# A change to a kernel

A Trainium2 kernel in Tile for eight cores. Each change is traced through the code before it is run; then its result is given, and at the end why.

## The inputs

From the reference program:

~~~python
kernel_name = 'mk_xattn_ffn_d1_seqx_r8_6ff82c'
~~~

The reference program's inputs, by name, type and shape, before any split over the cores:

~~~text
x: bfloat16 [16, 256, 128]
ctx_1024: bfloat16 [16, 1601, 128]
L0_xattn_wq: bfloat16 [128, 128]
L0_xattn_bq: bfloat16 [128]
L0_xattn_wk: bfloat16 [128, 128]
L0_xattn_bk: bfloat16 [128]
L0_xattn_wv: bfloat16 [128, 128]
L0_xattn_bv: bfloat16 [128]
L0_xattn_wo: bfloat16 [128, 128]
L0_xattn_bo: bfloat16 [128]
L0_ffn_gate_w: bfloat16 [32, 128]
L0_ffn_gate_bias: bfloat16 [32]
L0_ffn_w_gate: bfloat16 [32, 64, 128]
L0_ffn_w_up: bfloat16 [32, 64, 128]
L0_ffn_w_down: bfloat16 [32, 128, 64]
L0_ffn_sh_gate: bfloat16 [128, 128]
L0_ffn_sh_up: bfloat16 [128, 128]
L0_ffn_sh_down: bfloat16 [128, 128]
~~~

## The kernel

This version passes the check below.

~~~python
import math
from collections import deque
from concourse import mybir, bass
import concourse.tile as tile
BF = mybir.dt.bfloat16
F32 = mybir.dt.float32
AF = mybir.ActivationFunctionType
OP = mybir.AluOpType
AX = mybir.AxisListType
ENG = mybir.EngineType
D = 128
NK = 1601
NKT = 13
KP = 1664
E = 32
NU = 17
BATCH = 2
NQ = 128
SHARD = ("core_a", "core_b", "hbm")
def input_shard_spec():
    return {"x": (SHARD, None, None), "ctx_1024": (SHARD, None, None)}
def kernel(tc, ins, outs):
    nc = tc.nc
    x, ctx = ins["x"], ins["ctx_1024"]
    SC = 1.0 / math.sqrt(8.0)
    LIMIT = 64.0
    with (
        tc.sbuf_pool(name="const", bufs=1) as cp,
        tc.sbuf_pool(name="work", bufs=2) as wp,
        tc.sbuf_pool(name="pp", bufs=10) as ppool,
        tc.sbuf_pool(name="lp", bufs=5) as lp,
        tc.tile_pool(name="dp", bufs=1, space=bass.MemoryType.DRAM) as dp,
        tc.psum_pool(name="pe", bufs=2) as pe_pool,
        tc.psum_pool(name="pacc", bufs=1) as pa,
        tc.psum_pool(name="pmm", bufs=3) as pm,
    ):
        def mm_tile(shape, dt=F32):
            return pm.tile(shape, dt, name="mm", tag="mm")
        keep = tc.keep_in_program_order
        xin = cp.tile([128, 4, 128], BF, name="xin")
        xv = x[:, :, :].rearrange("b (t p) d -> p (b t) d", p=128)
        wqkv = cp.tile([128, 3, 128], BF, name="wqkv")
        ctxT = cp.tile([128, 2, KP], BF, name="ctxT")
        bqk = cp.tile([128, 2], BF, name="bqk")
        warm = cp.tile([128, 1], F32, name="warm")
        mhalf = cp.tile([128, 4], F32, name="mhalf")
        idf = cp.tile([128, 128], F32, name="idf")
        idb = cp.tile([128, 128], BF, name="idb")
        nc.sync.dma_start(out=xin[:, 0:2, :], in_=xv[:, 0:2, :])
        nc.scalar.dma_start(out=wqkv[:, 0, :], in_=ins["L0_xattn_wk"][:, :])
        nc.scalar.dma_start(out=wqkv[:, 1, :], in_=ins["L0_xattn_wq"][:, :])
        nc.scalar.dma_start(out=wqkv[:, 2, :], in_=ins["L0_xattn_wv"][:, :])
        nc.scalar.dma_start(out=xin[:, 2:4, :], in_=xv[:, 2:4, :])
        nc.gpsimd.memset(idf[:], 0.0)
        nc.gpsimd.affine_select(
            out=idf[:], in_=idf[:], pattern=[[-1, 128]], compare_op=OP.not_equal,
            fill=1.0, base=0, channel_multiplier=1)
        nc.gpsimd.memset(mhalf[:], -0.5)
        nc.gpsimd.dma_start(out=bqk[:, 1:2], in_=ins["L0_xattn_bk"][:].unsqueeze(1))
        nc.gpsimd.dma_start(out=bqk[:, 0:1], in_=ins["L0_xattn_bq"][:].unsqueeze(1))
        nc.vector.memset(warm[:], 0.0)
        nc.scalar.activation(out=warm[:], in_=warm[:], func=AF.Exp)
        keep(nc.vector.tensor_copy(idb[:], idf[:]))
        mask = cp.tile([128, 8], F32, name="mask")
        keep(nc.vector.tensor_reduce(
            out=mask[:], in_=idf[:].rearrange("p (j s d) -> p s j d", j=2, s=8), op=OP.add, axis=AX.XY))
        maskb = cp.tile([128, 8], BF, name="maskb")
        keep(nc.vector.tensor_copy(maskb[:], mask[:]))
        headsel = cp.tile([128, 16], F32, name="headsel")
        keep(nc.vector.tensor_reduce(
            out=headsel[:], in_=idf[:].rearrange("p (h d) -> p h d", d=8), op=OP.add, axis=AX.X))
        ones = cp.tile([128, 128], BF, name="ones")
        nc.vector.memset(ones[:], 1.0)
        for b, c0, c1 in ((0, 0, 512), (0, 512, 1600), (1, 0, 800), (1, 800, 1600)):
            nc.sync.dma_start_transpose(out=ctxT[:, b, c0:c1], in_=ctx[b, c0:c1, :])
        bvb = cp.tile([128, 128], BF, name="bvb")
        nc.gpsimd.dma_start(out=bvb[:], in_=ins["L0_xattn_bv"][:].unsqueeze(0).to_broadcast([128, 128]))
        nc.gpsimd.dma_start(out=ctxT[:, :, 1600:1601], in_=ctx[:, 1600:1601, :].rearrange("b s d -> d b s"))
        vx = cp.tile([128, 2, NKT, 16, 32], BF, name="vx")
        nc.vector.memset(vx[:, 0, 0:4].rearrange("p t h f -> p (t h f)").bitcast(F32), 0.0)
        for a in range(2):
            nc.vector.memset(vx[:, 0, 0:4, 8 * a:8 * a + 8, 16 * a + 8], 1.0)
        def fill_vx():
            for b, t0, t1 in ((0, 4, 8), (0, 8, 13), (1, 0, 6), (1, 6, 13)):
                keep(nc.gpsimd.memset(vx[:, b, t0:t1].rearrange("p t h f -> p (t h f)").bitcast(F32), 0.0))
                for a in range(2):
                    keep(nc.gpsimd.memset(vx[:, b, t0:t1, 8 * a:8 * a + 8, 16 * a + 8], 1.0))
        bob = cp.tile([128, 128], BF, name="bob")
        nc.sync.dma_start(out=bob[:], in_=ins["L0_xattn_bo"][:].unsqueeze(0).to_broadcast([128, 128]))
        gbb = cp.tile([128, E], BF, name="gbb")
        nc.sync.dma_start(out=gbb[:], in_=ins["L0_ffn_gate_bias"][:].unsqueeze(0).to_broadcast([128, E]))
        won = cp.tile([128, 128], BF, name="won")
        nc.sync.dma_start(out=won[:], in_=ins["L0_xattn_wo"][:, :])
        gwT = cp.tile([128, E], BF, name="gwT")
        wgT = cp.tile([128, NU, 128], BF, name="wgT")
        wuT = cp.tile([128, NU, 128], BF, name="wuT")
        wdT = cp.tile([128, NU, 128], BF, name="wdT")
        wdn = cp.tile([128, E, 64], BF, name="wdn")
        nc.sync.dma_start(out=wdn[:], in_=ins["L0_ffn_w_down"][:, :, :].rearrange("e h i -> h e i"))
        nc.sync.dma_start_transpose(out=gwT[:], in_=ins["L0_ffn_gate_w"][:, :])
        nc.sync.dma_start_transpose(
            out=wgT[:, 0:16, :].rearrange("p a b -> p (a b)"),
            in_=ins["L0_ffn_w_gate"][:, :, :].rearrange("e i h -> (e i) h"))
        nc.sync.dma_start_transpose(
            out=wuT[:, 0:16, :].rearrange("p a b -> p (a b)"),
            in_=ins["L0_ffn_w_up"][:, :, :].rearrange("e i h -> (e i) h"))
        nc.sync.dma_start_transpose(out=wgT[:, 16, :], in_=ins["L0_ffn_sh_gate"][:, :])
        nc.sync.dma_start_transpose(out=wuT[:, 16, :], in_=ins["L0_ffn_sh_up"][:, :])
        nc.sync.dma_start_transpose(out=wdT[:, 16, :], in_=ins["L0_ffn_sh_down"][:, :])
        nc.sync.dma_start_transpose(out=wdT[:, 0:16, :], in_=wdn[:].rearrange("p e i -> p (e i)"))
        bqkf = cp.tile([128, 2], F32, name="bqkf")
        sel = cp.tile([128, E, 64], BF, name="sel")
        tiny = cp.tile([128, E], F32, name="tiny")
        cTz = cp.tile([128, 128], BF, name="cTz")
        gwf = cp.tile([128, E], F32, name="gwf")
        gbh = cp.tile([128, E], F32, name="gbh")
        woT = cp.tile([128, 128], F32, name="woT")
        xres = cp.tile([128, 4, 128], F32, name="xres")
        def late_consts():
            keep(nc.gpsimd.memset(slow[:].rearrange("p b t q -> p (b t q)"), 0.0))
            keep(nc.gpsimd.tensor_copy(out=sel[:], in_=idf[:, 0:E].unsqueeze(2).to_broadcast([128, E, 64])))
            keep(nc.gpsimd.iota(tiny[:], pattern=[[1, E]], base=0, channel_multiplier=0,
                           allow_small_or_imprecise_dtypes=True))
            nc.gpsimd.tensor_scalar(tiny[:], tiny[:], -1e-30, 0.0, op0=OP.mult, op1=OP.add)
            keep(nc.gpsimd.memset(cTz[:], 0.0))
            keep(nc.gpsimd.tensor_scalar(gbh[:], gbb[:], 0.5, None, op0=OP.add))
            keep(nc.gpsimd.tensor_copy(out=gwf[:], in_=gwT[:]))
            wt = mm_tile([128, 128], BF)
            nc.tensor.transpose(wt[:], won[:], idb[:])
            nc.vector.tensor_copy(woT[:], wt[:])
            keep(nc.gpsimd.tensor_tensor(out=xres[:], in0=xin[:],
                                         in1=bob[:].unsqueeze(1).to_broadcast([128, 4, 128]), op=OP.add))
        def layernorm(src, n, dst, keep=lambda i: i, sfx=""):
            st = wp.tile([128, n, 6], F32, name="st", tag="st")
            mv = wp.tile([128, n, 2], F32, name="mv", tag="mv")
            ve = wp.tile([128, n], F32, name="ve", tag="ve")
            rs = wp.tile([128, n], F32, name="rs", tag="rs")
            for t in range(n):
                keep(nc.vector.bn_stats(out=st[:, t, :], in_=src[:, t, :]))
            for t in range(n):
                keep(nc.vector.bn_aggr(out=mv[:, t, :], in_=st[:, t, :]))
            keep(nc.vector.tensor_scalar(ve[:], mv[:, :, 1], 1e-5, None, op0=OP.add))
            keep(nc.gpsimd.tensor_tensor(out=rs[:], in0=ve[:], in1=mhalf[:, 0:n], op=OP.pow))
            for t in range(n):
                nc.vector.tensor_scalar(dst[:, t, :], src[:, t, :], mv[:, t, 0:1], rs[:, t:t + 1],
                                        op0=OP.subtract, op1=OP.mult)
        kT = cp.tile([128, 2, KP], BF, name="kT")
        wT = cp.tile([128, 3, 128], BF, name="wT")
        qp = cp.tile([128, 2, 2, 8, NQ], BF, name="qp")
        xns = [cp.tile([128, 2, 128], BF, name=f"xn{b}") for b in range(2)]
        C = 66
        def proj_w(i):
            w = mm_tile([128, 128], BF)
            nc.tensor.transpose(w[:], wqkv[:, i, :], idb[:])
            if i == 2:
                nc.scalar.activation(out=wT[:, i, :], in_=w[:], func=AF.Copy)
            else:
                keep(nc.vector.tensor_copy(wT[:, i, :], w[:]))
        def q_transpose(b, t):
            xt = mm_tile([128, NQ], BF)
            nc.tensor.transpose(xt[:], xns[b][:, t, :], idb[:])
            xnT = wp.tile([128, NQ], BF, name="xnT", tag="xnT")
            nc.vector.tensor_copy(xnT[:], xt[:])
            return xnT
        def q_matmul(xnT):
            q = mm_tile([128, NQ])
            nc.tensor.matmul(q[:], lhsT=wT[:, 1, :], rhs=xnT[:], start=True, stop=True)
            return q
        kab = cp.tile([128, 2, 4], F32, name="kab")
        qab = cp.tile([128, 4], F32, name="qab")
        kmx = cp.tile([128, 2], F32, name="kmx")
        okf = cp.tile([128, 7], F32, name="okf")
        okg = cp.tile([128, 1], F32, name="okg")
        unsafe = cp.tile([1, 1], mybir.dt.int32, name="unsafe")
        slow = cp.tile([128, 2, 2, 2 * NQ], F32, name="slow")
        def q_heads(b, t, q):
            qs = wp.tile([128, NQ], BF, name="qs", tag="qs")
            nc.vector.tensor_scalar(qs[:], q[:], bqkf[:, 0:1], SC, op0=OP.add, op1=OP.mult)
            if b == 0 and t == 0:
                for s in range(8):
                    nc.vector.tensor_scalar(qp[:, b, t, s, :], qs[:], mask[:, s:s + 1], None, op0=OP.mult)
                    if s == 3:
                        q_abs(0, qs)
                        bound(0, 0, kab[:, 0, 0:1])
                return
            nc.gpsimd.tensor_tensor(
                out=qp[:, b, t], in0=qs[:].unsqueeze(1).to_broadcast([128, 8, NQ]),
                in1=maskb[:].unsqueeze(2).to_broadcast([128, 8, NQ]), op=OP.mult)
            q_abs(2 * b + t, qs)
        def k_abs(b, i, c0, c1):
            keep(nc.vector.tensor_reduce(out=kab[:, b, i:i + 1], in_=kT[:, b, c0:c1], op=OP.max, axis=AX.X,
                                         apply_absolute_value=True))
        def q_abs(ci, qs):
            keep(nc.vector.tensor_reduce(out=qab[:, ci:ci + 1], in_=qs[:], op=OP.max, axis=AX.X,
                                         apply_absolute_value=True))
        def bound(i, ci, ka):
            ab = wp.tile([128, 16], BF, name="ab", tag="ab")
            keep(nc.vector.tensor_scalar(ab[:], headsel[:], qab[:, ci:ci + 1], ka, op0=OP.mult, op1=OP.mult))
            bd = mm_tile([128, 16])
            nc.tensor.matmul(bd[:], lhsT=ones[:], rhs=ab[:], start=True, stop=True)
            bs = wp.tile([128, 16], F32, name="bs", tag="bs")
            keep(nc.vector.tensor_scalar(bs[:], bd[:], LIMIT, None, op0=OP.is_le, op1=OP.min,
                                         accum_out=okf[:, i:i + 1]))
        def proj_k(b, c0, c1):
            k = mm_tile([128, 512])
            nc.tensor.matmul(k[:, 0:c1 - c0], lhsT=wT[:, 0, :], rhs=ctxT[:, b, c0:c1], start=True, stop=True)
            nc.vector.tensor_scalar(kT[:, b, c0:c1], k[:, 0:c1 - c0], bqkf[:, 1:2], None, op0=OP.add)
        def proj_v(b, t0, t1):
            v = mm_tile([128, 4, 128])
            for t in range(t0, t1):
                kw = min(128, NK - t * 128)
                nc.tensor.matmul(v[0:kw, t - t0, :], lhsT=ctxT[:, b, t * 128:t * 128 + kw], rhs=wT[:, 2, :],
                                 start=True, stop=True)
            kw = min(128, NK - t0 * 128)
            for a in range(2):
                nc.vector.tensor_tensor(
                    out=vx[0:kw, b, t0:t1, 8 * a:8 * a + 8, 16 * a:16 * a + 8],
                    in0=v[0:kw, 0:t1 - t0, 64 * a:64 * a + 64].rearrange("p t (s d) -> p t s d", d=8),
                    in1=bvb[0:kw, 64 * a:64 * a + 64].rearrange("p (s d) -> p s d", d=8)
                        .unsqueeze(1).to_broadcast([kw, t1 - t0, 8, 8]),
                    op=OP.add)
        def project():
            proj_k(0, 128, 512)
            k_abs(0, 1, 128, 512)
            yield 3 * C, 1
            bound(1, 0, kab[:, 0, 1:2])
            yield 10, 1
            proj_v(0, 0, 4)
            yield 4 * C, 0
            proj_k(0, 512, 1024)
            k_abs(0, 2, 512, 1024)
            yield 4 * C, 1
            bound(2, 0, kab[:, 0, 2:3])
            yield 10, 0
            proj_v(0, 4, 8)
            yield 4 * C, 0
            proj_k(0, 1024, 1536)
            yield 4 * C, 0
            proj_v(0, 8, 12)
            yield 4 * C, 0
            proj_k(0, 1536, NK)
            k_abs(0, 3, 1024, NK)
            nc.vector.tensor_reduce(out=kmx[:, 0:1], in_=kab[:, 0, :], op=OP.max, axis=AX.X)
            proj_v(0, 12, 13)
            yield 2 * C, 1
            bound(3, 0, kab[:, 0, 3:4])
            yield 10, 0
            late_consts()
            yield C, 0
            for b, t in ((0, 1), (1, 0), (1, 1)):
                layernorm(xin[:, 2 * b + t:2 * b + t + 1, :], 1, xns[b][:, t:t + 1, :], keep)
                yield 0, 4
                xnT = q_transpose(b, t)
                yield C, 1
                q = q_matmul(xnT)
                q_heads(b, t, q)
                yield C, 2
                if b == 1:
                    bound(5 + t, 2 + t, kmx[:, 1:2])
                    yield 10, 1
                if (b, t) == (0, 1):
                    bound(4, 1, kmx[:, 0:1])
                    yield 10, 1
                    for c in range(4):
                        proj_k(1, 512 * c, min(NK, 512 * c + 512))
                        k_abs(1, c, 512 * c, min(NK, 512 * c + 512))
                        if c == 3:
                            nc.vector.tensor_reduce(out=kmx[:, 1:2], in_=kab[:, 1, :], op=OP.max, axis=AX.X)
                        yield 4 * C, 2
                        proj_v(1, 4 * c, min(NKT, 4 * c + 4))
                        yield 4 * C, 2
        def pv(acc, started, b, items):
            for (t, r, pt) in sorted(items, key=lambda it: it[1]):
                kw = min(128, NK - t * 128)
                for jj in range(2):
                    for j in range(4):
                        nc.tensor.matmul(
                            acc[32 * j:32 * j + 32, r * NQ:(r + 1) * NQ],
                            lhsT=vx[0:kw, b, t, 8 * jj + 4 * r + j, :],
                            rhs=pt[0:kw, jj, j * NQ:(j + 1) * NQ],
                            start=j not in started, stop=(t == NKT - 1 and jj == 1 and r == 1),
                            skip_group_check=True, tile_position=(0, 32 * j))
                        started.add(j)
        def load_flag():
            nc.vector.tensor_reduce(out=okg[:], in_=okf[:], op=OP.min, axis=AX.X)
            nc.vector.tensor_scalar(unsafe[:], okg[0:1, :], -1.0, 1.0, op0=OP.mult, op1=OP.add)
            return nc.values_load(unsafe[:], min_val=0, max_val=1)
        def safe_softmax():
            for b in range(2):
                nc.vector.tensor_copy(kT[:, b, NK:KP], kT[:, b, 0:KP - NK])
                nc.gpsimd.affine_select(
                    out=vx[:, b, NKT - 1], in_=vx[:, b, NKT - 1], pattern=[[0, 16], [0, 32]], compare_op=OP.is_ge,
                    fill=0.0, base=NK - 1 - (NKT - 1) * 128, channel_multiplier=-1)
            one16 = cp.tile([16, 128], F32, name="one16")
            nc.vector.memset(one16[:], 1.0)
            qst = cp.tile([128, 8, NQ], BF, name="qst")
            kst = cp.tile([128, 128], BF, name="kst")
            vst = cp.tile([128, 16, 32], BF, name="vst")
            mrun = cp.tile([128, 16, NQ], F32, name="mrun")
            mq = cp.tile([128, 16], F32, name="mq")
            mT = cp.tile([16, NQ], F32, name="mT")
            diag = cp.tile([16, 16, NQ], F32, name="diag")
            sacc = cp.tile([128, 2 * NQ], F32, name="sacc")
            pts = cp.tile([128, 512], BF, name="pts")
            def energy(i, shift):
                r, jj = i // 2, i % 2
                e = mm_tile([128, 512])
                nc.tensor.matmul(e[:], lhsT=kst[64 * jj:64 * jj + 64, :],
                                 rhs=qst[64 * jj:64 * jj + 64, 4 * r:4 * r + 4, :], start=True, stop=not shift,
                                 tile_position=(64 * jj, 0))
                if shift:
                    nc.tensor.matmul(e[:], lhsT=one16[:],
                                     rhs=diag[:, 8 * jj + 4 * r:8 * jj + 4 * r + 4, :].rearrange("p h q -> p (h q)"),
                                     start=False, stop=True)
                return e
            with tc.For_i(0, 2) as bi:
                with tc.For_i(0, 2) as qi:
                    nc.vector.tensor_copy(qst[:], qp[:, bass.ds(bi, 1), bass.ds(qi, 1)].rearrange(
                        "p a c s q -> p (a c s) q"))
                    nc.vector.memset(mrun[:], -3.0e38)
                    nc.vector.memset(sacc[:], 0.0)
                    with tc.For_i(0, NKT) as t:
                        nc.vector.tensor_copy(kst[:], kT[:, bass.ds(bi, 1), bass.ds(t * 128, 128)].rearrange(
                            "p a k -> p (a k)"))
                        for i in range(4):
                            h0 = 8 * (i % 2) + 4 * (i // 2)
                            mv = mrun[:, h0:h0 + 4, :].rearrange("p h q -> p (h q)")
                            nc.vector.tensor_tensor(out=mv, in0=mv, in1=energy(i, False)[:], op=OP.max)
                    for i in range(4):
                        mt = mm_tile([128, 4, 128])
                        for j in range(4):
                            nc.tensor.transpose(mt[:, j, :], mrun[:, 4 * i + j, :], idf[:])
                        nc.vector.tensor_reduce(out=mq[:, 4 * i:4 * i + 4], in_=mt[:], op=OP.max, axis=AX.X,
                                                negate=True)
                    mtp = mm_tile([16, NQ])
                    nc.tensor.transpose(mtp[:], mq[:], idf[:])
                    nc.vector.tensor_copy(mT[:], mtp[:])
                    nc.vector.tensor_tensor(
                        out=diag[:], in0=mT[:].unsqueeze(1).to_broadcast([16, 16, NQ]),
                        in1=idf[0:16, 0:16].unsqueeze(2).to_broadcast([16, 16, NQ]), op=OP.mult)
                    with tc.For_i(0, NKT) as t:
                        nc.vector.tensor_copy(kst[:], kT[:, bass.ds(bi, 1), bass.ds(t * 128, 128)].rearrange(
                            "p a k -> p (a k)"))
                        nc.vector.tensor_copy(vst[:], vx[:, bass.ds(bi, 1), bass.ds(t, 1)].rearrange(
                            "p a t h f -> p (a t h) f"))
                        for r in range(2):
                            pa2 = mm_tile([128, NQ])
                            for jj in range(2):
                                e = energy(2 * r + jj, True)
                                nc.scalar.activation(out=pts[:], in_=e[:], func=AF.Exp)
                                for j in range(4):
                                    nc.tensor.matmul(
                                        pa2[32 * j:32 * j + 32, :], lhsT=vst[:, 8 * jj + 4 * r + j, :],
                                        rhs=pts[:, j * NQ:(j + 1) * NQ], start=jj == 0, stop=jj == 1,
                                        skip_group_check=True, tile_position=(0, 32 * j))
                            nc.vector.tensor_tensor(out=sacc[:, r * NQ:(r + 1) * NQ], in0=sacc[:, r * NQ:(r + 1) * NQ],
                                                    in1=pa2[:], op=OP.add)
                    nc.vector.tensor_copy(slow[:, bass.ds(bi, 1), bass.ds(qi, 1), :].rearrange(
                        "p a c q -> p (a c q)"), sacc[:])
        def post(b, qt, accs, every, last):
            gain = 2.5 if last else 1.25
            R = lambda nm, shape, dt=F32: wp.tile(shape, dt, name=nm, tag=nm)
            if qt == 0 and b == 0:
                raw = accs
                accs = R("accs", [128, 2 * NQ])
                nc.vector.scalar_tensor_tensor(out=accs[:], in0=raw[:], scalar=okg[:], in1=slow[:, b, qt, :],
                                               op0=OP.mult, op1=OP.add)
            oq = mm_tile([128, 2, 4, 2, 16])
            for c in range(2):
                nc.tensor.transpose(oq[:, c].rearrange("p j a r -> p (j a r)"), accs[:, c * NQ:(c + 1) * NQ], idf[:])
            rec = R("rec", [128, 2, 2, 4])
            on = R("on", [128, 2, 2, 4, 8])
            nc.vector.reciprocal(rec[:], oq[:, :, :, :, 8].rearrange("p c j a -> p a c j"))
            for a in range(2):
                nc.vector.tensor_tensor(
                    out=on[:, a], in0=oq[:, :, :, a, 0:8],
                    in1=rec[:, a].unsqueeze(3).to_broadcast([128, 2, 4, 8]), op=OP.mult)
            yield 262, 2
            onp = mm_tile([128, NQ])
            nc.tensor.transpose(onp[:], on[:].rearrange("p a c j d -> p (a c j d)"), idf[:])
            onT = R("onT", [128, NQ])
            nc.vector.tensor_copy(onT[:], onp[:])
            yield 131, 1
            yo = mm_tile([128, 128])
            nc.tensor.matmul(yo[:], lhsT=onT[:], rhs=woT[:], start=True, stop=True)
            x2 = R("x2", [128, 128])
            nc.vector.tensor_tensor(out=x2[:], in0=yo[:], in1=xres[:, 2 * b + qt, :], op=OP.add)
            hh = R("hh", [128, 1, 128])
            layernorm(x2[:].unsqueeze(1), 1, hh)
            yield 262, 3
            ht = mm_tile([128, NQ])
            nc.tensor.transpose(ht[:], hh[:, 0, :], idf[:])
            hT = R("hT", [128, NQ], BF)
            hTf = R("hTf", [128, NQ])
            if last:
                nc.scalar.activation(out=hTf[:], in_=ht[:], func=AF.Copy)
            else:
                nc.vector.tensor_copy(hTf[:], ht[:])
            nc.vector.tensor_copy(hT[:], ht[:])
            yield 131, 1
            lg = mm_tile([128, E])
            nc.tensor.matmul(lg[:], lhsT=hTf[:], rhs=gwf[:], start=True, stop=True)
            th = R("th", [128, E])
            nc.scalar.activation(out=th[:], in_=lg[:], func=AF.Tanh, scale=0.5)
            sb = R("sb", [128, E])
            nc.vector.scalar_tensor_tensor(out=sb[:], in0=th[:], scalar=0.5, in1=gbh[:], op0=OP.mult, op1=OP.add)
            v4 = sb[:].rearrange("p (g k) -> p g k", k=2)
            mx = R("mx", [128, 16])
            sm = R("sm", [128, 16])
            nc.vector.tensor_tensor(out=mx[:], in0=v4[:, :, 0], in1=v4[:, :, 1], op=OP.max)
            nc.vector.tensor_tensor(out=sm[:], in0=v4[:, :, 0], in1=v4[:, :, 1], op=OP.add)
            mx2 = mx[:].rearrange("p (g k) -> p g k", k=2)
            sm2 = sm[:].rearrange("p (g k) -> p g k", k=2)
            g1 = R("g1", [128, 8])
            g2 = R("g2", [128, 8])
            gs = R("gs", [128, 8])
            nc.vector.tensor_tensor(out=g1[:], in0=mx2[:, :, 0], in1=mx2[:, :, 1], op=OP.add)
            nc.vector.tensor_tensor(out=g2[:], in0=sm2[:, :, 0], in1=sm2[:, :, 1], op=OP.max)
            nc.vector.tensor_tensor(out=gs[:], in0=g1[:], in1=g2[:], op=OP.max)
            g8 = R("g8", [128, 8])
            nc.vector.max(out=g8[:], in_=gs[:])
            mk = R("mk", [128, E])
            nc.vector.scalar_tensor_tensor(
                out=mk[:].rearrange("p (g k) -> p g k", k=4),
                in0=gs[:].unsqueeze(2).to_broadcast([128, 8, 4]), scalar=g8[:, 3:4],
                in1=sb[:].rearrange("p (g k) -> p g k", k=4), op0=OP.is_ge, op1=OP.mult)
            nc.vector.tensor_tensor(out=mk[:], in0=mk[:], in1=tiny[:], op=OP.add)
            so = R("so", [128, E])
            nc.vector.tensor_scalar(so[:], th[:], 0.5, 0.5, op0=OP.mult, op1=OP.add)
            m8 = R("m8", [128, 8])
            nc.vector.max(out=m8[:], in_=mk[:])
            sl = R("sl", [128, E])
            ssum = R("ssum", [128, 1])
            nc.vector.scalar_tensor_tensor(out=sl[:], in0=mk[:], scalar=m8[:, 7:8], in1=so[:],
                                           op0=OP.is_ge, op1=OP.mult, accum_out=ssum[:])
            nc.vector.tensor_scalar(ssum[:], ssum[:], 1e-20, None, op0=OP.add)
            nc.vector.reciprocal(ssum[:], ssum[:])
            cb = R("cb", [128, E], BF)
            nc.vector.tensor_scalar(cb[:], sl[:], ssum[:], gain, op0=OP.mult, op1=OP.mult)
            def combine():
                ct = mm_tile([E, NQ], BF)
                nc.tensor.transpose(ct[:], cb[:], idb[:])
                if last:
                    nc.vector.tensor_copy(cTz[0:E, :], ct[:])
                    return None
                cT = R("cT", [E, NQ], BF)
                nc.vector.tensor_copy(cT[:], ct[:])
                cTd = dp.tile([E, NQ], BF, name=f"cTd{b}_{qt}")
                ccs = R("ccs", [128, 16, NQ], BF)
                nc.sync.dma_start(out=cTd[:], in_=cT[:])
                for a in range(2):
                    nc.sync.dma_start(
                        out=ccs[64 * a:64 * a + 64],
                        in_=cTd[:].rearrange("(u a) w -> a u w", a=2)[a].unsqueeze(0).to_broadcast([64, 16, NQ]))
                return ccs
            yield C, 0
            hid = R("hid", [128, NU, NQ], BF)
            groups = [[16]] + [list(range(4 * i, 4 * i + 4)) for i in range(4)]
            for gi, grp in enumerate(groups):
                w = len(grp) * NQ
                if last:
                    gu = pe_pool.tile([128, 2, 512], F32, name="e", tag="e")
                    g, up = gu[:, 0], gu[:, 1]
                else:
                    g = mm_tile([128, 512])
                for k, u in enumerate(grp):
                    nc.tensor.matmul(g[:, k * NQ:(k + 1) * NQ], lhsT=wgT[:, u, :], rhs=hT[:], start=True, stop=True)
                s1 = lp.tile([128, 512], BF, name="s1l") if last else R("s1", [128, 512], BF)
                ho = hid[:, grp[0]:grp[0] + len(grp), :].rearrange("p u w -> p (u w)")
                if last:
                    nc.scalar.activation(out=s1[:, 0:w], in_=g[:, 0:w], func=AF.Silu)
                else:
                    tt = R("tt", [128, 512], BF)
                    nc.scalar.activation(out=tt[:, 0:w], in_=g[:, 0:w], func=AF.Tanh, scale=0.5)
                    nc.vector.scalar_tensor_tensor(out=s1[:, 0:w], in0=tt[:, 0:w], scalar=1.0, in1=g[:, 0:w],
                                                   op0=OP.add, op1=OP.mult)
                yield len(grp) * C - (w - 100), 1
                if not last:
                    up = mm_tile([128, 512])
                for k, u in enumerate(grp):
                    nc.tensor.matmul(up[:, k * NQ:(k + 1) * NQ], lhsT=wuT[:, u, :], rhs=hT[:], start=True, stop=True)
                if last:
                    uc = lp.tile([128, 512], BF, name="uc")
                    nc.scalar.activation(out=uc[:, 0:w], in_=up[:, 0:w], func=AF.Copy)
                    eng = nc.gpsimd if gi < 3 else nc.vector
                    eng.tensor_tensor(out=ho, in0=s1[:, 0:w], in1=uc[:, 0:w], op=OP.mult)
                elif gi == 0:
                    nc.vector.scalar_tensor_tensor(out=ho, in0=s1[:, 0:w], scalar=0.5, in1=up[:, 0:w],
                                                   op0=OP.mult, op1=OP.mult)
                else:
                    nc.vector.tensor_tensor(out=ho, in0=s1[:, 0:w], in1=up[:, 0:w], op=OP.mult)
                yield len(grp) * C, 1
                if gi == (4 if last else 2):
                    ccs = combine()
                    yield C, 0
            if not last:
                yield 0, 4
            yacc = mm_tile([128, 128])
            first = True
            ccp = []
            if last:
                for i in range(2):
                    ccp.append(pe_pool.tile([128, 2, 512], F32, name="e", tag="e"))
                    for u in range(8 * i, 8 * i + 8):
                        nc.tensor.matmul(ccp[i][:, (u // 4) % 2, (u % 4) * NQ:(u % 4 + 1) * NQ],
                                         lhsT=sel[:, 2 * u:2 * u + 2, :].rearrange("p a b -> p (a b)"),
                                         rhs=cTz[:], start=True, stop=True)
            for gi, grp in enumerate(groups):
                if gi:
                    ho = hid[:, grp[0]:grp[0] + 4, :].rearrange("p u w -> p (u w)")
                    if last:
                        cc = ccp[(gi - 1) // 2][:, (gi - 1) % 2]
                        if gi % 2 == 0:
                            cs = lp.tile([128, 512], BF, name="cs")
                            nc.scalar.activation(out=cs[:], in_=cc, func=AF.Copy)
                            cc = cs[:]
                    else:
                        cc = ccs[:, grp[0]:grp[0] + 4, :].rearrange("p u w -> p (u w)")
                    nc.vector.tensor_tensor(out=ho, in0=ho, in1=cc, op=OP.mult)
                for k, u in enumerate(grp):
                    nc.tensor.matmul(yacc[:], lhsT=hid[:, u, :], rhs=wdT[:, u, :], start=first, stop=(u == 15),
                                     skip_group_check=True)
                    first = False
                if gi:
                    yield 4 * C, 0
            ob = R("ob", [128, 128], BF)
            nc.vector.tensor_tensor(out=ob[:], in0=x2[:], in1=yacc[:], op=OP.add)
            with tc.collective(replica_groups=[list(range(8))], shared_outs=[every[:]], sems=1) as cc_:
                (recv,) = cc_.sems
                cc_.remote_dma_broadcast_einops(every[:], ob[:], remote_sem=recv, repeat="R p f -> S p R f")
                cc_.wait_inc(recv, 16, acquire=[every[:]])
            ov = outs[0][:, :, :].rearrange("(r b) (t p) d -> b t p r d", b=2, p=128)
            nc.sync.dma_start(out=ov[b, qt], in_=every[:])
        layernorm(xin[:, 0:1, :], 1, xns[0][:, 0:1, :], keep)
        fill_vx()
        proj_w(0)
        proj_w(1)
        keep(nc.vector.tensor_copy(bqkf[:], bqk[:]))
        proj_k(0, 0, 128)
        k_abs(0, 0, 0, 128)
        xnT = q_transpose(0, 0)
        proj_w(2)
        q = q_matmul(xnT)
        q_heads(0, 0, q)
        chunks = [(0, 0), (0, 1), (1, 0), (1, 1)]
        rounds = [(ci, t, r) for ci in range(4) for t in range(NKT) for r in range(2)]
        background = deque([[project(), 0]])
        queue = deque()
        accs_of, started = {}, {}
        credit = 0
        def emit_pv(ci, items, final):
            b, qt = chunks[ci]
            if ci not in accs_of:
                accs_of[ci] = pa.tile([128, 512], F32, name="acc", tag="acc")
                started[ci] = set()
            pv(accs_of[ci], started[ci], b, items)
            if final:
                accs = wp.tile([128, 2 * NQ], F32, name="accs", tag="accs")
                if ci == 0:
                    nc.vector.tensor_copy(accs[:], accs_of[ci][:, 0:2 * NQ])
                else:
                    nc.vector.scalar_tensor_tensor(out=accs[:], in0=accs_of[ci][:, 0:2 * NQ], scalar=okg[:],
                                                   in1=slow[:, b, qt, :], op0=OP.mult, op1=OP.add)
                every = cp.tile([128, 8, 128], BF, name=f"every{ci}")
                nc.gpsimd.tensor_copy(out=every[:, 0, 0:1], in_=accs[:, 0:1])
                return post(b, qt, accs, every, ci == 3)
        with tc.manual_schedule(engines={ENG.PE, ENG.Activation}):
            cur = []
            held = []
            guarded = False
            for idx, (ci, t, r) in enumerate(rounds):
                b, qt = chunks[ci]
                kw = min(128, NK - t * 128)
                e = pe_pool.tile([128, 2, 512], F32, name="e", tag="e")
                for jj in range(2):
                    nc.tensor.matmul(
                        e[0:kw, jj, :], lhsT=kT[64 * jj:64 * jj + 64, b, t * 128:t * 128 + kw],
                        rhs=qp[64 * jj:64 * jj + 64, b, qt, 4 * r:4 * r + 4, :], start=True, stop=True,
                        tile_position=(64 * jj, 0))
                oki = ci + 3 if ci else (0 if t == 0 else 1 if t < 4 else 2 if t < 8 else 3)
                pt = ppool.tile([128, 2, 512], BF, name="pt", tag="pt")
                nc.scalar.activation(out=pt[0:kw], in_=e[0:kw], func=AF.Exp, scale=okf[0:kw, oki:oki + 1])
                cur.append((t, r, pt))
                credit = min(credit, 300) + 904 - 372
                if queue and queue[0][0] <= idx - 2:
                    _, qci, items, final = queue.popleft()
                    p = emit_pv(qci, items, final)
                    credit -= 109 + 66 * 2 * len(items)
                    if p is not None:
                        held.append([p, idx + 1])
                end = t == NKT - 1 and r == 1
                if len(cur) == BATCH or end:
                    queue.append((idx, ci, cur, end))
                    cur = []
                switched = False
                for g in list(background):
                    while credit > 0 and g[1] <= idx:
                        try:
                            cost, wait = next(g[0])
                        except StopIteration:
                            background.remove(g)
                            break
                        credit -= cost + (0 if switched else 109)
                        switched = True
                        g[1] = idx + wait
                if not guarded and not background:
                    flag = load_flag()
                    guarded = True
                    checked = idx + 3
                if guarded and idx == checked:
                    with tc.If(flag):
                        safe_softmax()
                if guarded and idx >= checked:
                    background.extend(held)
                    held.clear()
            while queue:
                _, qci, items, final = queue.popleft()
                p = emit_pv(qci, items, final)
                if p is not None:
                    background.append([p, 0])
            nc.scalar.activation(out=warm[:], in_=warm[:], func=AF.Silu)
        for g, _ in background:
            for _ in g:
                pass
~~~

## The check

Each version is built for the chip and then run in the instruction-level simulator with its race detector on. The run must end, and the outputs must be finite and agree with the reference within bounds. A version can fail by a data race, a semaphore race, a deadlock, NaN or inf, wrong values, a read of memory that it has not written, or a refusal by the build. The simulator fills memory that was never written with NaN and refuses most reads of bytes that still belong to an earlier tile. Tile gives a tile its slot at its first write; tiles of one tag take their slots in the order in which the code first writes them, while other ready work may be reordered; a deadlock over slots is found when the kernel is built. The race detector takes semaphore waits and drains, with what follows from them, as order. Queue order serves between TensorE's matmuls and transposes, except in the row-tile case below; on another engine it does not order a compute instruction's write after an earlier compute instruction's read, whatever the distance. It also counts as data races, when nothing orders them, two engines on one PSUM bank and 32-partition quadrant, reads included; two matmuls from different row tiles of one tiling mode into one bank and quadrant; and two Pool instructions in which different Q7 cores both read or both write the same 16 partitions, the cores being counted from each operand's start partition. A wait on an engine's compute instruction covers its earlier compute instructions. Most reads of SBUF or PSUM bytes last written under another tensor's name are refused, padding included.

## Change 1, to the kernel above

~~~diff
--- before.py
+++ after.py
@@ -58,6 +58,8 @@
         nc.gpsimd.memset(mhalf[:], -0.5)
         nc.gpsimd.dma_start(out=bqk[:, 1:2], in_=ins["L0_xattn_bk"][:].unsqueeze(1))
         nc.gpsimd.dma_start(out=bqk[:, 0:1], in_=ins["L0_xattn_bq"][:].unsqueeze(1))
+        ones = cp.tile([128, 128], BF, name="ones")
+        keep(nc.vector.memset(ones[:], 1.0))
         nc.vector.memset(warm[:], 0.0)
         nc.scalar.activation(out=warm[:], in_=warm[:], func=AF.Exp)
         keep(nc.vector.tensor_copy(idb[:], idf[:]))
@@ -69,8 +71,6 @@
         headsel = cp.tile([128, 16], F32, name="headsel")
         keep(nc.vector.tensor_reduce(
             out=headsel[:], in_=idf[:].rearrange("p (h d) -> p h d", d=8), op=OP.add, axis=AX.X))
-        ones = cp.tile([128, 128], BF, name="ones")
-        nc.vector.memset(ones[:], 1.0)
         for b, c0, c1 in ((0, 0, 512), (0, 512, 1600), (1, 0, 800), (1, 800, 1600)):
             nc.sync.dma_start_transpose(out=ctxT[:, b, c0:c1], in_=ctx[b, c0:c1, :])
         bvb = cp.tile([128, 128], BF, name="bvb")
@@ -175,14 +175,20 @@
         slow = cp.tile([128, 2, 2, 2 * NQ], F32, name="slow")
         def q_heads(b, t, q):
             qs = wp.tile([128, NQ], BF, name="qs", tag="qs")
+            if b == 0 and t == 0:
+                for s in range(3):
+                    nc.scalar.activation(out=qp[:, b, t, s, :], in_=q[:], func=AF.Identity,
+                                         bias=qbias[:, s:s + 1], scale=qscale[:, s:s + 1])
+                keep(nc.vector.tensor_scalar(qs[:], q[:], bqkf[:, 0:1], SC, op0=OP.add, op1=OP.mult))
+                head = lambda s: keep(nc.vector.tensor_scalar(qp[:, b, t, s, :], qs[:], mask[:, s:s + 1], None,
+                                                              op0=OP.mult))
+                head(3)
+                q_abs(0, qs)
+                bound(0, 0, kab[:, 0, 0:1], lambda: head(4))
+                for s in range(5, 8):
+                    head(s)
+                return
             nc.vector.tensor_scalar(qs[:], q[:], bqkf[:, 0:1], SC, op0=OP.add, op1=OP.mult)
-            if b == 0 and t == 0:
-                for s in range(8):
-                    nc.vector.tensor_scalar(qp[:, b, t, s, :], qs[:], mask[:, s:s + 1], None, op0=OP.mult)
-                    if s == 3:
-                        q_abs(0, qs)
-                        bound(0, 0, kab[:, 0, 0:1])
-                return
             nc.gpsimd.tensor_tensor(
                 out=qp[:, b, t], in0=qs[:].unsqueeze(1).to_broadcast([128, 8, NQ]),
                 in1=maskb[:].unsqueeze(2).to_broadcast([128, 8, NQ]), op=OP.mult)
@@ -193,11 +199,12 @@
         def q_abs(ci, qs):
             keep(nc.vector.tensor_reduce(out=qab[:, ci:ci + 1], in_=qs[:], op=OP.max, axis=AX.X,
                                          apply_absolute_value=True))
-        def bound(i, ci, ka):
+        def bound(i, ci, ka, between=lambda: None):
             ab = wp.tile([128, 16], BF, name="ab", tag="ab")
             keep(nc.vector.tensor_scalar(ab[:], headsel[:], qab[:, ci:ci + 1], ka, op0=OP.mult, op1=OP.mult))
             bd = mm_tile([128, 16])
             nc.tensor.matmul(bd[:], lhsT=ones[:], rhs=ab[:], start=True, stop=True)
+            between()
             bs = wp.tile([128, 16], F32, name="bs", tag="bs")
             keep(nc.vector.tensor_scalar(bs[:], bd[:], LIMIT, None, op0=OP.is_le, op1=OP.min,
                                          accum_out=okf[:, i:i + 1]))
@@ -223,52 +230,52 @@
             proj_k(0, 128, 512)
             k_abs(0, 1, 128, 512)
             yield 3 * C, 1
+            proj_v(0, 0, 4)
+            yield 4 * C, 1
             bound(1, 0, kab[:, 0, 1:2])
-            yield 10, 1
-            proj_v(0, 0, 4)
-            yield 4 * C, 0
+            yield 10, 0
             proj_k(0, 512, 1024)
             k_abs(0, 2, 512, 1024)
             yield 4 * C, 1
+            proj_v(0, 4, 8)
+            yield 4 * C, 0
             bound(2, 0, kab[:, 0, 2:3])
             yield 10, 0
-            proj_v(0, 4, 8)
-            yield 4 * C, 0
             proj_k(0, 1024, 1536)
             yield 4 * C, 0
             proj_v(0, 8, 12)
             yield 4 * C, 0
             proj_k(0, 1536, NK)
             k_abs(0, 3, 1024, NK)
-            nc.vector.tensor_reduce(out=kmx[:, 0:1], in_=kab[:, 0, :], op=OP.max, axis=AX.X)
+            keep(nc.vector.tensor_reduce(out=kmx[:, 0:1], in_=kab[:, 0, :], op=OP.max, axis=AX.X))
             proj_v(0, 12, 13)
             yield 2 * C, 1
             bound(3, 0, kab[:, 0, 3:4])
             yield 10, 0
             late_consts()
-            yield C, 0
             for b, t in ((0, 1), (1, 0), (1, 1)):
                 layernorm(xin[:, 2 * b + t:2 * b + t + 1, :], 1, xns[b][:, t:t + 1, :], keep)
-                yield 0, 4
-                xnT = q_transpose(b, t)
-                yield C, 1
-                q = q_matmul(xnT)
-                q_heads(b, t, q)
-                yield C, 2
-                if b == 1:
-                    bound(5 + t, 2 + t, kmx[:, 1:2])
-                    yield 10, 1
-                if (b, t) == (0, 1):
-                    bound(4, 1, kmx[:, 0:1])
-                    yield 10, 1
-                    for c in range(4):
-                        proj_k(1, 512 * c, min(NK, 512 * c + 512))
-                        k_abs(1, c, 512 * c, min(NK, 512 * c + 512))
-                        if c == 3:
-                            nc.vector.tensor_reduce(out=kmx[:, 1:2], in_=kab[:, 1, :], op=OP.max, axis=AX.X)
-                        yield 4 * C, 2
-                        proj_v(1, 4 * c, min(NKT, 4 * c + 4))
-                        yield 4 * C, 2
+            yield C, 2
+            for c in range(4):
+                xnT = None
+                if c < 3:
+                    b, t = (c + 1) // 2, (c + 1) % 2
+                    xnT = q_transpose(b, t)
+                    yield C, 0
+                proj_k(1, 512 * c, min(NK, 512 * c + 512))
+                k_abs(1, c, 512 * c, min(NK, 512 * c + 512))
+                yield 4 * C, 1
+                if c < 3:
+                    q_heads(b, t, q_matmul(xnT))
+                    yield C, 0
+                proj_v(1, 4 * c, min(NKT, 4 * c + 4))
+                yield 4 * C, 1
+            nc.vector.tensor_reduce(out=kmx[:, 1:2], in_=kab[:, 1, :], op=OP.max, axis=AX.X)
+            bound(4, 1, kmx[:, 0:1])
+            yield 10, 1
+            bound(5, 2, kmx[:, 1:2])
+            bound(6, 3, kmx[:, 1:2])
+            yield 10, 0
         def pv(acc, started, b, items):
             for (t, r, pt) in sorted(items, key=lambda it: it[1]):
                 kw = min(128, NK - t * 128)
@@ -531,17 +538,32 @@
                 cc_.wait_inc(recv, 16, acquire=[every[:]])
             ov = outs[0][:, :, :].rearrange("(r b) (t p) d -> b t p r d", b=2, p=128)
             nc.sync.dma_start(out=ov[b, qt], in_=every[:])
+        qscale = cp.tile([128, 8], F32, name="qscale")
+        qbias = cp.tile([128, 8], F32, name="qbias")
         layernorm(xin[:, 0:1, :], 1, xns[0][:, 0:1, :], keep)
         fill_vx()
-        proj_w(0)
-        proj_w(1)
-        keep(nc.vector.tensor_copy(bqkf[:], bqk[:]))
-        proj_k(0, 0, 128)
-        k_abs(0, 0, 0, 128)
-        xnT = q_transpose(0, 0)
-        proj_w(2)
-        q = q_matmul(xnT)
-        q_heads(0, 0, q)
+        def spin(n):
+            w = mm_tile([128, 128])
+            for _ in range(n):
+                nc.tensor.matmul(w[:], lhsT=ones[:], rhs=ones[:], start=True, stop=True)
+        with tc.manual_schedule(engines={ENG.PE}):
+            spin(26)
+            proj_w(0)
+            spin(1)
+            proj_w(1)
+            spin(2)
+            keep(nc.vector.tensor_copy(bqkf[:], bqk[:]))
+            nc.gpsimd.tensor_scalar(qscale[:], mask[:], SC, 0.0, op0=OP.mult, op1=OP.add)
+            nc.gpsimd.tensor_scalar(qbias[:], qscale[:], bqkf[:, 0:1], 0.0, op0=OP.mult, op1=OP.add)
+            proj_k(0, 0, 128)
+            k_abs(0, 0, 0, 128)
+            xnT = q_transpose(0, 0)
+            spin(1)
+            proj_w(2)
+            spin(2)
+            q = q_matmul(xnT)
+            spin(6)
+            q_heads(0, 0, q)
         chunks = [(0, 0), (0, 1), (1, 0), (1, 1)]
         rounds = [(ci, t, r) for ci in range(4) for t in range(NKT) for r in range(2)]
         background = deque([[project(), 0]])
~~~

### Trace

1. The hunks in order.
- `ones` (cp, bf16 [128,128]) and its memset move ahead of `warm`, and the memset is now kept in order.
- `q_heads` for (0,0): heads 0 to 2 become ScalarE Identity activations from PSUM `q` with `qscale`/`qbias` columns. Heads 3 to 7 stay on VectorE, kept.
- `bound` gains a `between` callback after its matmul.
- `project()`: the first two `bound` calls swap places with `proj_v`; the three layernorms are hoisted; q steps interleave with batch 1's `proj_k`/`proj_v`; bounds 4, 5 and 6 go last. The `okf` columns written are 1 to 6.
- Prologue: new `qscale`/`qbias` (fp32 [128,8]), `spin` matmuls into tag `mm` (3 slots), and TensorE under `manual_schedule`.

2. Is `ones` written before its new early reader, `spin(26)`? `keep(nc.vector.memset(ones[:], 1.0))` stands far above it under the same name. Tile adds the VectorE-to-TensorE wait. Both matmul operands are bf16 [128,128] and the output is 128 fp32 columns, 512 bytes in one bank.

3. Can the spins deadlock over `mm`? The first writes are spin26 (slot 0), `proj_w(0)` (slot 1), spin1 (slot 2), `proj_w(1)` (slot 0 again), then the later tiles in code order. A spin tile has no reader, so its slot frees once its own matmuls finish. `proj_w(0)`'s slot frees on the VectorE copy, which needs only its transpose and, being kept, the VectorE instruction traced last before it. `proj_w(2)` frees on a ScalarE copy. In `q_heads`, `bd` is written only after the reads of `q` have finished, with the spin(6) tile between them. These are three consecutive tiles of the tag, and the spin(6) tile depends on nothing after it. No cycle appears.

4. Are the new operands legal and filled? `qscale = mask*SC` on Pool reads `mask`, written by a VectorE reduce. `qbias = qscale*bqkf[:,0:1]` follows the copy into `bqkf`. All are SBUF, and both Pool ops start at partition 0, so each core reads only its own 16 partitions. The activation gives mask·SC·q + mask·SC·bq, which is the old (q+bq)·SC·mask up to rounding; masked rows give exactly 0. ScalarE may read PSUM. Its reads of `q` and the VectorE read share a bank, and Tile serializes same-bank pairs of engines within a tensor.

5. Does `between` upset the kept VectorE order? The order is qs, head 3, `q_abs`, ab, head 4, bs, heads 5 to 7. Only bs waits on `bd`, whose matmul needs ab, which is earlier. The order is consistent.

6. `project()` is a generator, so its emission point decides who writes before whom. In round idx the loop first emits the energy matmuls and then `scale=okf[0:kw, oki:oki + 1]`. Only afterwards does it advance the background. `oki` is 0 for t=0, 1 for t=1..3, 2 for t=4..7, 3 for t≥8. With two rounds per t, column 1 is first read at idx 2, so `bound(1, ...)` must be emitted in round 0 or 1. Is it?

7. Hand run with C=66.
- idx 0: credit 0+904−372 = 532. `proj_k(0,128,512)` yields (198, 1); the switch adds 109, leaving 225. `g[1]` = 1, so `g[1] <= idx` fails and the round ends.
- idx 1: min(225,300)+532 = 757. `proj_v(0, 0, 4)` yields `4 * C, 1`: 264+109, leaving 384. `g[1]` = 2. The inner loop stops with credit in hand; `bound(1, 0, ...)` comes after that yield and has not run.
- idx 2: (ci,t,r) = (0,1,0), `oki` = 1. The Exp is emitted with `okf[0:128, 1:2]` as scale. Only then does the background run `bound(1)`.

8. Could anything else have written column 1 of `okf`? The only writer is `accum_out=okf[:, i:i + 1]` in `bound`. Up to this moment only `bound(0, ...)` has run, filling column 0. There is no memset of `okf`; it lives in `cp` with bufs=1 under its own name. Tile orders by traced accesses, so the later write of column 1 is put after this read, not before it. In the old order, `bound(1)` came directly after the first wait and so ran at idx 1; the swap with a wait of 1 between is what moves it to idx 2. The Exp at idx 2 therefore takes a scale from bytes nobody has written, which the simulator holds as NaN.

9. The other columns, continuing the run.
- idx 2: credit 832; bound1 leaves 713, `proj_k(0,512,1024)` 449, wait until 3.
- idx 3: 832−373 for pv = 459; `proj_v(0,4,8)` leaves 86, bound2 76, `proj_k(0,1024,1536)` −188. Column 2 is written before idx 8.
- idx 4: `proj_v(0,8,12)`. idx 5: the `proj_k` tail. idx 6: bound3 and `late_consts`. Column 3 is ahead of idx 16.
- idx 8 to 16 take the c=0..3 steps, and `bound(4)` falls at idx 17, before its use at idx 26. Bounds 5 and 6 follow at idx 18, before 52.
So only column 1 is late.

10. Does hoisting the layernorms hurt? Tags `st`, `mv`, `ve`, `rs` have two slots. The third use waits for the first's unkept normalise op, which depends only on earlier work. `kmx[:, 1:2]` is reduced after all four `k_abs(1, c, ...)`. These places hold.

11. Weighing: steps 2 to 5, 9 and 10 close. Step 7 depends on Python arithmetic alone and so holds on every schedule: round 2 reads `okf` column 1 before its first write. NaN in that chunk's probabilities would be the consequence, but the root and first event is the read of unwritten memory. The forecast is a failure as a read of never-written bytes.

Verdict before the run: it reads memory that it has not written, or goes out of bounds (chance of passing: 4 in 100).

### Result

The version read memory that it had not written, or went out of bounds.

~~~text
concourse.bass_interp.WorkerFailure: Worker process crashed during simulation: 1 (exit code 1), 2 (exit code 1), 3 (exit code 1), 4 (exit code 1), 5 (exit code 1), 6 (exit code 1), 7 (exit code 1), 8 (exit code 1)
Worker 1 raised RuntimeError: Attempt to read data for sbuf tensor okf_194 (id: 44) accessed memory that's uninitialized
(The other workers' errors are in this exception's `raised`, and on stderr.)
~~~

## Trying a fix

Steps 7 and 8 found this fault. The message's `okf_194` is the tile `okf`, whose column 1 round 2 reads before `bound(1, ...)` exists. `bound(1, ...)` must be emitted in round 1, so `yield 4 * C, 1` after `proj_v(0, 0, 4)` needs wait 0; the swap stays.

~~~diff
--- before.py
+++ after.py
@@ -232,5 +232,5 @@
             yield 3 * C, 1
             proj_v(0, 0, 4)
-            yield 4 * C, 1
+            yield 4 * C, 0
             bound(1, 0, kab[:, 0, 1:2])
             yield 10, 0
~~~

Round 1 keeps credit 384 after `proj_v(0, 0, 4)`, so `bound(1, ...)` now follows there, one round ahead of its reader. Recounted, bounds 2 and 3 fall in rounds 2 and 5, bound 4 in round 16, bounds 5 and 6 in round 17, all before first use at 8, 16, 26, 52 and 78. The `mm` tiles of `proj_v` and `bd` free by earlier work. The remaining risk is a fault elsewhere in the change that the crash hid. Chance of passing: 88 in 100.

The patched version passed the check.

The run confirms that column 1 is now written before round 2 reads it and that no other fault stops this version in the simulator; a chip did not run it. The patch cures the fault and keeps the swap with `proj_v`. It gives up the round of distance between `proj_v(0, 0, 4)` and `bound(1, ...)`, and moves `proj_k(0, 512, 1024)` into round 1. Putting `bound(1, ...)` back before `proj_v` would mend it too.

## Why change 1 failed

An instruction reads what was written by instructions traced before it; this follows from the code and from Tile's dependency tracking. The loop traces a round's Exp before it advances the generator, so a column that the generator writes has to be written in an earlier round than its first reader. Before the change only one waiting step, after `proj_k(0, 128, 512)`, stood ahead of `bound(1, ...)`; the change made it two.

A chip would be harmed too (not run): the Exp's scale would be leftover SBUF bytes, since nothing in the code fills the column earlier.

The trace in hindsight. Step 7 decided it, with step 8 ruling out another writer; the message confirms the buffer but not the column. Recounting the credit gives the same 532, 225, 757 and 384, and at idx 2 832, 713 and 449.

Step 9 holds on a recount of the failing version. At idx 4 no pv call is due, since `queue[0][0]` is 3 and `queue[0][0] <= idx - 2` fails: credit −188+532 = 344, less 109+264 for `proj_v(0,8,12)`, is −29. At idx 5 a pv call with two items is due, and its charge is 109+66·4 = 373. That leaves 130 of −29+532 = 503, and the `proj_k` tail runs there. Counting on puts `bound(3)` at idx 6, `bound(4)` at idx 17 and bounds 5 and 6 at idx 18, as the step says.

The patched version shifts these to idx 5, 16 and 17, so its pass bears out that the bounds come early enough, though not the exact rounds of step 9.

To carry over. When steps of a generator that interleaves with a main loop are reordered, count by credit and wait at which round each write is emitted, and compare it with the round whose instruction reads it, noting whether the reader is emitted before the generator advances.
